# A change to a kernel

A Trainium2 kernel in raw Bass. Each change is traced through the code before it is run; then its result is given, and at the end why.

## The inputs

From the reference program:

~~~python
kernel_name = 'mk_seq_preln_d1_jaxref_r8_7d34bc'
_drawn_inputs = setup_inputs
def setup_inputs(seed: int=0):
    np.random.seed(seed)
    _w = jnp.asarray
    def _L0_attn_setup():
        import jax, jax.numpy as jnp
        import numpy as np
        key = jax.random.key(seed)
        k1, k2, k3 = jax.random.split(key, 3)
        N, S, D = (8, 256, 128)
        x = jax.random.normal(k1, (N, S, D), dtype=jnp.float32)
        std = np.sqrt(2.0 / D).astype(np.float32)
        w_lhs = jax.random.normal(k2, (1, 1, D), dtype=jnp.float32) * std
        w_rhs = jax.random.normal(k3, (1, 1, D), dtype=jnp.float32) * std
        return {'x': x, 'w_lhs': w_lhs, 'w_rhs': w_rhs}
    _L0_attn_in = _L0_attn_setup()
    def _L0_ffn_setup():
        import math
        import jax, jax.numpy as jnp
        import numpy as np
        TOP_K = 2
        _GELU_C = math.sqrt(2.0 / math.pi)
        def gelu_new(x):
            return 0.5 * x * (1.0 + jnp.tanh(_GELU_C * (x + 0.044715 * x * x * x)))
        key = jax.random.key(seed)
        ks = jax.random.split(key, 6)
        B, T, C, E, H = (2, 256, 128, 8, 512)
        s_in = 1.0 / math.sqrt(C)
        s_hid = 1.0 / math.sqrt(H)
        return {'x': jax.random.normal(ks[0], (B, T, C), dtype=jnp.float32), 'router_w': jax.random.normal(ks[1], (E, C), dtype=jnp.float32) * s_in, 'w_fc': jax.random.normal(ks[2], (E, C, H), dtype=jnp.float32) * s_in, 'b_fc': jax.random.normal(ks[3], (E, H), dtype=jnp.float32) * 0.02, 'w_proj': jax.random.normal(ks[4], (E, H, C), dtype=jnp.float32) * s_hid, 'b_proj': jax.random.normal(ks[5], (E, C), dtype=jnp.float32) * 0.02}
    _L0_ffn_in = _L0_ffn_setup()
    _d = {'L0_attn_x': _L0_attn_in['x'], 'L0_attn_w_lhs': _L0_attn_in['w_lhs'], 'L0_attn_w_rhs': _L0_attn_in['w_rhs'], 'L0_ffn_router_w': _L0_ffn_in['router_w'], 'L0_ffn_w_fc': _L0_ffn_in['w_fc'], 'L0_ffn_b_fc': _L0_ffn_in['b_fc'], 'L0_ffn_w_proj': _L0_ffn_in['w_proj'], 'L0_ffn_b_proj': _L0_ffn_in['b_proj']}
    _x0 = _d['L0_attn_x']
    _d['L0_attn_x'] = jax.random.normal(jax.random.fold_in(jax.random.key(seed), 1), (4, 1024, 128), dtype=_x0.dtype)
    del _x0
    return _d
def setup_inputs(seed=0):
    import zlib
    import numpy as np
    out = dict(_drawn_inputs(seed))
    spreads = {}
    factors = {'L0_ffn_b_fc': 6.116, 'L0_ffn_b_proj': 4.093}
    for name, (base, spread) in spreads.items():
        noise = np.random.default_rng([zlib.crc32(name.encode()), seed]).standard_normal(out[name].shape)
        drawn = base * np.exp(spread * noise) if base else spread * noise
        out[name] = jnp.asarray(drawn.astype(out[name].dtype))
    for name, factor in factors.items():
        out[name] = (out[name] * factor).astype(out[name].dtype)
    return out
~~~

## The kernel

This version passes the check below. Parts that the changes do not touch are left out, as marked.

~~~python
from contextlib import ExitStack
import concourse.bass as bass
from concourse import mybir
P = 128
F32 = mybir.dt.float32
F32R = mybir.dt.float32r
F16 = mybir.dt.float16
U32 = mybir.dt.uint32
I32 = mybir.dt.int32
ALU = mybir.AluOpType
ACT = mybir.ActivationFunctionType
AX_X = mybir.AxisListType.X
RMAX = bass.bass_isa.ReduceOp.max
EPS = 1e-5
TOP = 2.0 ** 14
def preln_attention_moe(nc, x, w_lhs, w_rhs, router_wT, w_fc, b_fc, w_proj, b_proj, out):
    NT = x.shape[1]
    D = x.shape[2]
    E = router_wT.shape[1]
    HID = w_fc.shape[2]
    HC = HID // P
    B = 4
    BT = NT // B
    S = BT * P
    N = NT * P
    K = 2
    ROW = D + 2
    H = 2
    W = H * P
    NB = 8
    NTILES = -(-((K * N + E * (W - 1)) // W) // NB) * NB
    EARLY = ((K * (N - S) - E * (W - 1)) // W) // NB * NB
    assert EARLY == 2 * NB
    NH = 4
    slots = nc.dram_tensor("slots", [E * N, ROW], F32, kind="Internal").ap()
    SPARE = K * N + E * W
    results = nc.dram_tensor("results", [SPARE + NTILES * W, D], F32, kind="Internal").ap()
    assert D == P and NT % (B * 8) == 0 and E == 8
    with ExitStack() as ctx:
        def sb(name, shape, dt):
            return ctx.enter_context(nc.sbuf_tensor(name, shape, dt))
        def sem(name):
            return ctx.enter_context(nc.semaphore(name))
        TU = BT // 2
        UNITS = 2 * B
        HALF = TU * P
        AUG = D + 1 + E
        RING = 12
        assert HALF == 512 and TU == 4
        res = sb("res", [P, NT, D], F32)
        h_all = sb("h_all", [P, 2 * BT * AUG], F32)
        h_aug = h_all[:, :].rearrange("p (a t c) -> p a t c", a=2, t=BT)
        hT_hi = sb("hT_hi", [P, 2, S], F32R)
        hT_lo = sb("hT_lo", [P, 2, S], F32R)
        q_hi = sb("q_hi", [P, 2, S], F32R)
        q_lo = sb("q_lo", [P, 2, S], F32R)
        prob = sb("prob", [P, RING * HALF], F32)
        probT = prob[:, :].rearrange("p (a n) -> p a n", a=RING)
        neg_piece = sb("neg_piece", [P, 2, TU, 2], F32)
        neg_max = sb("neg_max", [P, 2, TU], F32)
        neg_cols = sb("neg_cols", [P, TU, P], F32)
        neg_rows = sb("neg_rows", [P, HALF], F32R)
        ones_r = sb("ones_r", [P, P], F32R)
        inv_sum = sb("inv_sum", [P, 2, TU], F32)
# ... lines 65 to 82 left out
        h2 = sb("h2", [P, TU, D], F32)
        raw_fc = sb("raw_fc", [P, E * HID], F32)
        raw_proj = sb("raw_proj", [P, E * HID], F32)
        wfc_hi = sb("wfc_hi", [P, E, HID], F16)
        wfc_lo = sb("wfc_lo", [P, E, HID], F16)
        wpr = raw_proj[:, :].rearrange("p (e c d) -> p e c d", e=E, c=HC)
        slots_in = sb("slots_in", [P, NB * H * ROW], F32)
        bfc = sb("bfc", [P, E, HC], F32)
# ... lines 91 to 94 left out
        piece_peak = sb("piece_peak", [P, BT], F32)
        peak = sb("peak", [P, 1], F32)
        peaks = sb("peaks", [P, 1], F32)
        pow2 = sb("pow2", [P, 1], F32)
        scale_up = sb("scale_up", [P, 1], F32)
# ... lines 100 to 112 left out
        slot_f = sb("slot_f", [P, BT, K], F32)
        slot = sb("slot", [P, NT, K], I32)
        next_slot = sb("next_slot", [P, E], F32)
        row_id = sb("row_id", [P, NT, K], F32)
        before = sb("before", [P, P], F16)
        ones16 = sb("ones16", [P, P], F16)
        stage = sb("stage", [P, 2, BT, K, ROW], F32)
        empty = raw_fc[:, 0:E * H * ROW].rearrange("p (e h r) -> p e h r", e=E, h=H)
        region = sb("region", [P, E], F32)
        count = sb("count", [P, E], F32)
# ... lines 123 to 125 left out
        last_row = sb("last_row", [P, E], F32)
        tile_id = sb("tile_id", [P, NTILES], F32)
        past = sb("past", [P, NTILES, E], F32)
        first = sb("first", [P, E], F32)
        used = sb("used", [P, E], F32)
# ... lines 131 to 148 left out
        biased = h_all[:, NH * W:2 * NH * W].rearrange("p (a h d) -> p a h d", a=NH, h=H)
        hid = raw_fc[:, :].rearrange("p (a c n) -> p a c n", a=NH, c=HC)
        gated_all = prob[:, 0:NB * H * D].rearrange("p (a h d) -> p a h d", a=NB, h=H)
        gated = [[gated_all[:, a, h, :] for h in range(H)] for a in range(NB)]
        result_row = [sb(f"result_row{a}", [P, H], I32) for a in range(NB)]
        row_gate = sb("row_gate", [P, NB, H], F32)
        bank = [ctx.enter_context(nc.psum_tensor(f"bank{i}", [P, 512], F32)) for i in range(2)]
        sc_ps = ctx.enter_context(nc.psum_tensor("sc_ps", [P, 4, 512], F32))
        av_ps = ctx.enter_context(nc.psum_tensor("av_ps", [P, 2, 512], F32))
        att = av_ps[:, :, :].rearrange("p a (t c) -> p (a t) c", t=2)
        def rank_at(b):
            return bank[1][:, 0:(BT + 1) * E] if b + 1 < B else av_ps[:, 1, 256:256 + (BT + 1) * E]
# ... lines 161 to 197 left out
        inv_made = sem("inv_made")
        res_made = sem("res_made")
        lgpart_made = sem("lgpart_made")
        lg_made = sem("lg_made")
# ... lines 202 to 212 left out
        gate_exp = sem("gate_exp")
        taken_made = sem("taken_made")
        ranked = sem("ranked")
        ranks_made = sem("ranks_made")
        ranks_kept = sem("ranks_kept")
        slots_made = sem("slots_made")
        meta_made = sem("meta_made")
        peak_made = sem("peak_made")
        peaks_made = sem("peaks_made")
        scales_made = sem("scales_made")
        dve_chain = sem("dve_chain")
        waited_apart = sem("waited_apart")
        w_scaled = sem("w_scaled")
        w_split = sem("w_split")
        empty_made = sem("empty_made")
        emptied = sem("emptied")
        dispatched = [sem(f"dispatched{a}") for a in range(2)]
        table_made = sem("table_made")
        xs_in = [sem(f"xs_in{a}") for a in range(NB)]
        xT_made = sem("xT_made")
        first_turned = sem("first_turned")
        stepped = sem("stepped")
        gelu_done = sem("gelu_done")
        biased_made = sem("biased_made")
        gated_made = sem("gated_made")
        row_made = sem("row_made")
        returned = [sem(f"returned{a}") for a in range(NB)]
        results_in = [sem(f"results_in{b}") for b in range(B)]
        summed = sem("summed")
        added = sem("added")
        stored = sem("stored")
        block = ctx.enter_context(nc.Block())
        N_CONSTS = 20
        FIRST = [(r, c) for r in range(TU) for c in range(2)]
        SECOND = [(4, 0), (5, 0), (4, 1), (6, 0), (5, 1), (7, 0), (6, 1), (7, 1)]
        AGAIN = [(r, 1) for r in range(TU)]
        BLOCKS = FIRST + SECOND + AGAIN
        MAXES = len(FIRST) + len(SECOND)
        EXPS = 2 * BT
        def kept(r):
            return sc_ps[:, r % TU, :]
        def block_bank(n):
            r, c = BLOCKS[n]
            if n < len(FIRST):
                return kept(r) if c == 0 else bank[r % 2][:, :]
            if n < MAXES:
                return bank[(r + 1) % 2][:, :] if c == 0 else kept(r)
            return bank[1][:, :]
        def exp_bank(n):
            i = (n % BT) // 2
            if n % 2 == 0:
                return kept(i)
            return bank[(i + 1) % 2][:, :] if n < BT else bank[1][:, :]
        def exp_rows(n):
            i = (n % BT) // 2
            return (i, TU + i)[n % 2] if n < BT else (TU + i, i)[n % 2]
        SCORED_WITH = {9: 2, 11: 4, 13: 6}
        SCORED = [n for n in range(len(FIRST) + len(SECOND)) if n not in SCORED_WITH]
        SHIFTED = [n for n in range(2 * BT) if n not in (8, 11, 13)]
        GROUP = 4
        def scored_at(b, n):
            return len(SCORED) * b + SCORED.index(n) + 1
        def shifted_at(b, n):
            return len(SHIFTED) * b + sum(m < n for m in SHIFTED) + 1
        def attended_at(m):
            return m // GROUP + 1
        def maxed_at(b, n):
            return MAXES * b + n + 1
        def exp_at(b, n):
            return EXPS * b + n + 1
        def token_tile(u, t):
            return u * TU + t
        PIECES = BT
        def piece(i):
            return raw_fc[:, i * HID:(i + 1) * HID], wfc_hi[:, i, :], wfc_lo[:, i, :]
        def over(ap, n):
            return ap.unsqueeze(1).to_broadcast([P, n, E])
        def per(ap, n):
            return ap.unsqueeze(2).to_broadcast([P, n, E])
        def make_table(eng, link, settle, early, parts=(0, 1)):
            of = slice(0, EARLY) if early else slice(EARLY, NTILES)
            n = of.stop - of.start
            k_, e_, row, last = tile_id[:, of], of_expert[:, of], tile_row[:, of], tile_last[:, of]
            if 0 in parts:
                link(eng.tensor_tensor(count[:, :], next_slot[:, :], region[:, :], ALU.subtract))
                yield
                settle()
                link(eng.tensor_scalar(tiles[:, :], count[:, :], 0.0 if early else float(W - 1), None, ALU.add))
                yield
                settle()
                link(eng.tensor_copy(tiles_i[:, :], tiles[:, :]))
                yield
                settle()
                link(eng.tensor_scalar(tiles_i[:, :], tiles_i[:, :], W.bit_length() - 1, None, ALU.logical_shift_right))
                yield
                settle()
# ... lines 309 to 315 left out
                else:
                    link(eng.tensor_tensor(ends[0][:, :], tiles[:, :], used[:, :], ALU.subtract))
                    yield
                    settle()
                link(eng.tensor_scalar(last_row[:, :], count[:, :], float(-W), 0.0, ALU.add, ALU.max))
                yield
                settle()
                for i in range(3):
                    w = 1 << i
                    eng.tensor_copy(ends[i + 1][:, 0:w], ends[i][:, 0:w])
                    link(eng.tensor_tensor(ends[i + 1][:, w:E], ends[i][:, w:E], ends[i][:, 0:E - w], ALU.add))
                    yield
                    settle()
# ... lines 329 to 331 left out
            if 1 in parts:
# ... lines 333 to 388 left out
                settle()
                link(eng.scalar_tensor_tensor(out=row, in0=e_, scalar=float(N), in1=last, op0=ALU.mult, op1=ALU.add))
                yield
                settle()
# ... lines 393 to 396 left out
                settle()
                link(eng.tensor_reduce(turn_number[:, turns], digits[:, turns, :], AX_X, ALU.add))
                yield
                settle()
# ... lines 401 to 403 left out
                if early:
                    link(eng.tensor_scalar(offset[:, :], first[:, :], float(EARLY), None, ALU.min))
                    yield
                    settle()
                    link(eng.tensor_scalar(used[:, :], ends[3][:, :], float(EARLY), None, ALU.min))
                    yield
                    settle()
# ... lines 411 to 414 left out
        def wait_apart(eng, sem, value):
            eng.wait_ge(sem, value)
            eng.sem_inc(waited_apart, 1)
        def later(i, least=1):
            return not isinstance(i, int) or i >= least
        def run_tiles(eng, load_experts, step, lag, ahead, between):
            for first in range(0, EARLY, NB):
                load_experts(first)
                for a in range(NB):
                    step(first + a, a)
            between()
            last = NTILES // NB - ahead
            with eng.Fori(EARLY // NB, last) as i:
                load_experts(i * NB)
                for a in range(NB):
                    step(i * NB + a, a)
            for first in range(last * NB, NTILES, NB):
                load_experts(first)
                for a in range(NB):
                    step(first + a, a)
            load_experts(NTILES)
            for k in range(NTILES, NTILES + lag):
                step(k, k % NB)
        DIGIT = E.bit_length() - 1
        def no_experts(first):
            pass
        def expert_loader(engine, of):
            def load_digits(turn):
                return engine.value_load(turn_experts[0:1, bass.ds(turn, 1)], min_val=0, max_val=E ** NB - 1)
            def load_experts(first):
                if isinstance(first, int) and first == NTILES:
                    of.update({-3: of[NB - 3], -2: of[NB - 2], -1: of[NB - 1]})
                    return
                turn = first // NB
                if isinstance(first, int) and first == 0:
                    digits = {0: load_digits(turn)}
                else:
                    digits = {-1: load_digits(turn - 1), 0: load_digits(turn)}
                for place in range(-3 if -1 in digits else 0, NB):
                    of[place] = (digits[place // NB] >> (DIGIT * (place % NB))) & (E - 1)
            return load_experts
        def up_ps(a, c):
            return sc_ps[:, 2 * (a % 2) + c // 2, (c % 2) * W:(c % 2 + 1) * W]
        def tile_there(k):
            return not isinstance(k, int) or 0 <= k < NTILES
        def up_at(k):
            return k + 1
        def turned_at(k):
            return k - 1 if not isinstance(k, int) else max(k - 1, 1)
        def down_at(k):
            return k + 4 if not isinstance(k, int) else min(k + 4, NTILES + 2)
        @block.sync
        def _(sp):
            sp.dma_start(res[:, 0:TU, :], x[:, 0:TU, :]).then_inc(x0_in, 16)
            sp.dma_start(res[:, TU:BT, :], x[:, TU:BT, :]).then_inc(x_in[0], 16)
            sp.dma_start(w_d[:, 0:1], w_lhs).then_inc(w_in, 16)
            sp.dma_start(w_d[:, 1:2], w_rhs).then_inc(w_in, 16)
            sp.dma_start(rwT[:, :], router_wT).then_inc(rw_in, 16)
            for b in range(1, B):
                sp.dma_start(res[:, b * BT:(b + 1) * BT, :], x[:, b * BT:(b + 1) * BT, :]).then_inc(x_in[b], 16)
            sp.dma_start(bfc[:, :, :], b_fc).then_inc(small_in, 16)
            sp.dma_start(bpr[:, :, :], b_proj.unsqueeze(0).to_broadcast([P, E, D])).then_inc(small_in, 16)
            sp.dma_start(raw_fc[:, :], w_fc.rearrange("c e h -> c (e h)")).then_inc(wfc_in, 16)
            sp.dma_start(raw_proj[:, :], w_proj.rearrange("p e c d -> p (e c d)")).then_inc(wpr_in, 16)
            sp.wait_ge(emptied, 32)
            sp.wait_ge(dispatched[0], 16 * K * 2 * BT)
            sp.wait_ge(dispatched[1], 16 * K * BT)
            sp.wait_ge(w_split, PIECES)
            sp.wait_ge(table_made, 1)
            def all_dispatched():
                for a in range(2):
                    sp.wait_ge(dispatched[a], 16 * K * 2 * BT)
                sp.wait_ge(table_made, 2)
            def load(k, a):
                start = sp.value_load(tile_start[0:1, bass.ds(k, 1)], min_val=0, max_val=E * N - W)
                if later(k, NB):
                    if isinstance(k, int) and k < NB + 3:
                        sp.wait_ge(stepped, turned_at(k - NB))
                    sp.wait_ge(row_made, k - NB + 2)
                sp.dma_start(xs[a], slots[bass.ds(start, W), :].rearrange("(p h) r -> p h r", h=H)).then_inc(xs_in[a], 16)
            run_tiles(sp, no_experts, load, 0, 0, all_dispatched)
            for a in range(NB):
                sp.wait_ge(returned[a], 16 * H * NTILES // NB)
            both = results[0:K * N, :].rearrange("(t p k) d -> p t (k d)", p=P, k=K)
            for b in range(B):
                half = (raw_fc, raw_proj)[b // 2][:, :].rearrange("p (t x) -> p t x", x=K * D)
                sp.dma_start(half[:, (b % 2) * BT:(b % 2 + 1) * BT, :], both[:, b * BT:(b + 1) * BT, :]).then_inc(results_in[b], 16)
            for b in range(B):
                sp.wait_ge(added, b + 1)
                sp.dma_start(out[:, b * BT:(b + 1) * BT, :], res[:, b * BT:(b + 1) * BT, :]).then_inc(stored, 16)
            sp.wait_ge(stored, 16 * B)
        @block.gpsimd
        def _(pool):
            for m in (ident, ident16):
                pool.memset(m[:, :], 0.0).then_inc(consts, 1)
            pool.memset(minus_half[:, :], -0.5).then_inc(consts, 1)
            pool.iota(expert_id[:, :, :], pattern=[[0, BT], [1, E]], base=0, channel_multiplier=0,
                      allow_small_or_imprecise_dtypes=True).then_inc(consts, 1)
            pool.iota(region[:, :], pattern=[[N, E]], base=0, channel_multiplier=0,
                      allow_small_or_imprecise_dtypes=True).then_inc(consts, 1)
            pool.iota(next_slot[:, :], pattern=[[N, E]], base=0, channel_multiplier=0,
                      allow_small_or_imprecise_dtypes=True).then_inc(consts, 1)
            pool.iota(row_id[:, :, :], pattern=[[K * P, NT], [1, K]], base=0, channel_multiplier=K,
                      allow_small_or_imprecise_dtypes=True).then_inc(consts, 1)
            for of in (slice(0, EARLY), slice(EARLY, NTILES)):
                pool.iota(tile_id[:, of], pattern=[[1, of.stop - of.start]], base=0, channel_multiplier=0,
                          allow_small_or_imprecise_dtypes=True).then_inc(consts, 1)
            for a in range(NB):
                ins = pool.memset(digit[:, a:a + 1], float(E ** a))
            ins.then_inc(consts, 1)
            pool.iota(place[:, :], pattern=[[1, H]], base=0, channel_multiplier=H,
                      allow_small_or_imprecise_dtypes=True).then_inc(consts, 1)
            pool.iota(spare[:, :, :], pattern=[[W, NTILES], [1, H]], base=SPARE, channel_multiplier=H,
                      allow_small_or_imprecise_dtypes=True).then_inc(consts, 1)
            pool.memset(taken[:, BT:BT + 1, :], 0.0).then_inc(consts, 1)
            pool.memset(ones16[:, :], 1.0).then_inc(consts, 1)
            pool.memset(ones_r[:, :].bitcast(F32), 1.0).then_inc(consts, 1)
            pool.memset(neg_cols[:, :, :], 0.0).then_inc(consts, 1)
            pool.memset(h_aug[:, :, :, D:D + 1], 1.0).then_inc(consts, 1)
            pool.wait_ge(consts, N_CONSTS - 3)
            pool.affine_select(out=before[:, :], in_=ones16[:, :], compare_op=ALU.is_gt, fill=0.0,
                               base=0, pattern=[[1, P]], channel_multiplier=-1).then_inc(consts, 1)
            for m in (ident, ident16):
                pool.affine_select(out=m[:, :], in_=m[:, :], compare_op=ALU.not_equal, fill=1.0,
                                   base=0, pattern=[[-1, P]], channel_multiplier=1).then_inc(consts, 1)
            def scale(u):
                pool.wait_ge(moments_made, u + 1)
                if u >= 2:
                    pool.wait_ge(shift_made, u - 1)
                pool.tensor_scalar(neg_mean[:, u % 2, :], moments[:, u % 2, :, 0], -1.0, 1.0, ALU.mult, ALU.mult).then_inc(mean_turned, 1)
                pool.wait_ge(var_made, u + 1)
                if u >= 2:
                    pool.wait_ge(h_made, TU * (u - 1))
                    pool.wait_ge(spread_made, u - 1)
                pool.tensor_tensor(rstd[:, u % 2, :], var_eps[:, u % 4, :], minus_half[:, 0:TU], ALU.pow).then_inc(rstd_made, 1)
                pool.wait_ge(rstd_made, u + 1)
                pool.wait_ge(mean_turned, u + 1)
                pool.tensor_tensor(shift[:, u % 2, :], neg_mean[:, u % 2, :], rstd[:, u % 2, :], ALU.mult).then_inc(shift_made, 1)
            def scale_ln2(u):
                mine = rstd2[:, (u // 2) % 2, (u % 2) * TU:(u % 2 + 1) * TU]
                pool.wait_ge(ln2_moments, u + 1)
                pool.tensor_scalar(neg_mean2[:, u % 2, :], moments2[:, u % 2, :, 0], -1.0, 1.0, ALU.mult, ALU.mult).then_inc(ln2_mean, 1)
                pool.wait_ge(ln2_var, u + 1)
                if u >= 2:
                    pool.wait_ge(h2hi_made, TU * (u - 1))
                if u >= 4:
                    pool.wait_ge(gap_made, u // 2 - 1)
                pool.tensor_tensor(mine, var2[:, u % 2, :], minus_half[:, 0:TU], ALU.pow).then_inc(ln2_rstd, 1)
                pool.wait_ge(ln2_rstd, u + 1)
                pool.wait_ge(ln2_mean, u + 1)
                pool.tensor_tensor(shift2[:, u % 2, :], neg_mean2[:, u % 2, :], mine, ALU.mult).then_inc(ln2_shift, 1)
            def low_part(i):
                raw, hi, lo = piece(i)
                pool.wait_ge(w_scaled, i + 1)
                pool.tensor_tensor(lo, raw, hi, ALU.subtract).then_inc(w_split, 1)
            EMPTY_PIECES = -(-E * H * ROW // HID)
            def clear_empty():
                pool.wait_ge(w_split, EMPTY_PIECES)
                pool.memset(empty, 0.0).then_inc(empty_made, 1)
                pool.wait_ge(empty_made, 1)
                pool.iota(empty[:, :, :, D], pattern=[[W, E], [1, H]], base=K * N, channel_multiplier=H,
                          allow_small_or_imprecise_dtypes=True).then_inc(empty_made, 1)
            def store_empty(half):
                pool.wait_ge(empty_made, 2)
                first = slots.rearrange("(e n) r -> e n r", e=E)[:, 0:W, :].rearrange("e (p h) r -> p e (h r)", h=H)
                of = slice(half * E // 2, (half + 1) * E // 2)
                pool.dma_start(first[:, of, :], empty[:, of, :, :].rearrange("p e h r -> p e (h r)")).then_inc(emptied, 16)
            def dispatch(b, i):
                t, k = divmod(i, K)
                n = b * BT + t
                pool.wait_ge(h2lo_made, n + 1)
                pool.wait_ge(meta_made, b + 1)
                if n == 0:
                    pool.wait_ge(emptied, 32)
                pool.indirect_dma_start(out=slots[:, :], out_offset=bass.IndirectOffsetOnAxis(ap=slot[:, n, k:k + 1], axis=0),
                                        in_=stage[:, b % 2, t, k, :], in_offset=None).then_inc(dispatched[b % 2], 16)
            PACE_OWN = (11, 12, 13, 14, 15)
            PACE_MAX = (0, 2, 4)
            PACE_NEXT = (0, 1, 2, 3, 4, 5, 6, 7)
            SCATTERS = K * BT
            assert len(PACE_OWN) + len(PACE_MAX) + len(PACE_NEXT) == SCATTERS
            def dispatch_own(b):
                for i, n in enumerate(PACE_OWN):
                    pool.wait_ge(exp_made, exp_at(b + 1, n))
                    dispatch(b, i)
            def dispatch_max(b):
                for i, n in enumerate(PACE_MAX):
                    pool.wait_ge(max_made, maxed_at(b + 2, n))
                    dispatch(b, len(PACE_OWN) + i)
            def dispatch_next(b, part):
                for i, n in enumerate(PACE_NEXT):
                    if i // 4 == part:
                        pool.wait_ge(exp_made, exp_at(b + 2, n))
                        dispatch(b, len(PACE_OWN) + len(PACE_MAX) + i)
            for u in range(4):
                scale(u)
            for b in range(B):
                if b == 1:
                    for i in range(4):
                        low_part(i)
                if b >= 2:
                    dispatch_max(b - 2)
                    dispatch_next(b - 2, 0)
                if b >= 1:
                    scale_ln2(2 * b - 1)
                if b == 1:
                    for i in range(4, 8):
                        low_part(i)
                    clear_empty()
                    for half in range(2):
                        store_empty(half)
                if b >= 2:
                    dispatch_next(b - 2, 1)
                if b >= 1 and b + 1 < B:
                    dispatch_own(b - 1)
                if b == B - 1:
                    for i in range(SCATTERS // 2):
                        dispatch(b - 1, i)
                if b + 2 < B:
                    scale(2 * b + 4)
                    scale(2 * b + 5)
                scale_ln2(2 * b)
                if b == 0:
                    pool.wait_ge(peak_made, 1)
                    pool.partition_all_reduce(peaks[:, :], peak[:, :], P, RMAX).then_inc(peaks_made, 1)
            for i in range(SCATTERS // 2, SCATTERS):
                dispatch(B - 2, i)
            scale_ln2(2 * B - 1)
            def give_back(k, a):
                pool.wait_ge(row_made, k + 1)
                wait_apart(pool, gated_made, k + 1)
                for h in range(H):
                    pool.indirect_dma_start(out=results[:, :], out_offset=bass.IndirectOffsetOnAxis(ap=result_row[a][:, h:h + 1], axis=0),
                                            in_=gated[a][h], in_offset=None).then_inc(returned[a], 16)
            def step(k, a):
                if later(k, 4):
                    pool.wait_ge(stepped, up_at(k) if tile_there(k) else min(k + 1, NTILES + 2))
                    give_back(k - 4, (a - 4) % NB)
                if isinstance(k, int) and 4 <= k < 4 + BT:
                    for i in range(K):
                        dispatch(B - 1, K * (k - 4) + i)
            run_tiles(pool, no_experts, step, 4, 0, lambda: None)
        @block.scalar
        def _(act):
            def normalise(u, t):
                act.wait_ge(shift_made, u + 1)
                b = u // 2
                if b >= 2:
                    act.wait_ge(av_done, attended_at(EXPS * (b - 1) - 1))
                act.activation(h_aug[:, b % 2, (u % 2) * TU + t, 0:D], res[:, token_tile(u, t), :], ACT.Identity,
                               bias=shift[:, u % 2, t:t + 1], scale=rstd[:, u % 2, t:t + 1]).then_inc(h_made, 1)
            def high_parts(u):
                act.wait_ge(h_turned, u + 1)
                b = u // 2
                cols = slice((u % 2) * HALF, (u % 2 + 1) * HALF)
                src = bank[u % 2 if u < 2 else 0][:, :]
                act.activation(hT_hi[:, b % 2, cols], src, ACT.Copy).then_inc(hThi_made, 1)
                act.activation(q_hi[:, b % 2, cols], src, ACT.Copy, scale=w_d[:, 2:3]).then_inc(qhi_made, 1)
            def keep_rows(u):
                act.wait_ge(neg_turned, u + 1)
                act.activation(neg_rows[:, :], bank[0][:, :], ACT.Copy).then_inc(rows_made, 1)
            def exponent(b, n):
                m = EXPS * b + n
                act.wait_ge(shifted, shifted_at(b, n))
                if m >= RING:
                    act.wait_ge(av_done, attended_at(m - RING))
                act.activation(probT[:, m % RING, :], exp_bank(n), ACT.Exp).then_inc(exp_made, 1)
            def make_h2(u, t):
# ... lines 683 to 690 left out
                bias = shift2[:, u % 2, t:t + 1]
                act.activation(h2[:, t, :], res[:, n, :], ACT.Identity, bias=bias, scale=scale).then_inc(h2_made, 1)
                high = stage[:, b % 2, (u % 2) * TU + t, :, :].bitcast(F16)[:, :, 0:D]
                act.activation(high, res[:, n, :].unsqueeze(1).to_broadcast([P, K, D]), ACT.Identity,
                               bias=bias, scale=scale).then_inc(h2hi_made, 1)
            def gate_exps(b):
                act.wait_ge(gap_made, b + 1)
                if b >= 1:
                    act.wait_ge(slots_made, 4 * b)
                act.activation(gate2[:, :], gap[:, :], ACT.Exp).then_inc(gate_exp, 1)
            def split_weights(i):
                raw, hi, lo = piece(i)
                if i == 0:
                    act.wait_ge(scales_made, 1)
                act.activation(hi, raw, ACT.Copy, scale=scale_up[:, 0:1])
                act.activation(raw, raw, ACT.Copy, scale=scale_up[:, 0:1]).then_inc(w_scaled, 1)
# ... lines 707 to 714 left out
            for b in range(B):
# ... lines 716 to 722 left out
                for n in range(BT):
                    exponent(b, n)
                    if n in (1, 2, 3, 4) and b + 1 < B:
                        u, t = divmod(2 * (n - 1), TU)
                        normalise(2 * b + 2 + u, t)
                        normalise(2 * b + 2 + u, t + 1)
                    if n in (2, 3, 4, 5) and b == 1:
                        split_weights(2 + n)
                    if n >= BT - 2 and b >= 1:
                        for t in (0, 1) if n == BT - 2 else (2, 3):
                            make_h2(2 * b - 1, t)
# ... lines 734 to 736 left out
                for n in range(BT, EXPS):
                    if n == BT + 2 and b + 1 < B:
                        high_parts(2 * b + 2)
                    if n == BT + 5 and b + 1 < B:
# ... lines 741 to 746 left out
            def copy_xT(k, a):
                if isinstance(k, int) and k < 2:
                    act.wait_ge(first_turned, k + 1)
                else:
                    act.wait_ge(stepped, turned_at(k))
                act.activation(xT[:, a % NH, :], bank[a % 2][:, :].bitcast(F16)[:, 0:2 * W], ACT.Copy).then_inc(xT_made, 1)
            def gelu(k, a):
                e = expert[a]
                act.wait_ge(stepped, up_at(k))
                if later(k, NH):
                    act.wait_ge(stepped, down_at(k - NH))
                for c in range(HC):
                    ins = act.activation(hid[:, a % NH, c, :], up_ps(a, c), ACT.Gelu_apprx_tanh,
                                         bias=bfc[:, e, c:c + 1], scale=scale_down[:, 0:1])
                ins.then_inc(gelu_done, 1)
            def step(k, a):
                if tile_there(k + 2):
                    copy_xT(k + 2, (a + 2) % NB)
                if tile_there(k):
                    gelu(k, a)
# ... lines 767 to 775 left out
        def _(pe):
            pe.wait_ge(consts, N_CONSTS)
            def turn_h(u):
                b = u // 2
                o = bank[u % 2 if u < 2 else 0]
                for t in range(TU):
                    pe.wait_ge(h_made, token_tile(u, t) + 1)
                    mm = pe.transpose(o[:, t * P:(t + 1) * P], h_aug[:, b % 2, (u % 2) * TU + t, 0:D], ident[:, :])
                mm.then_inc(h_turned, 1)
            def parts_made(u):
                pe.wait_ge(hThi_made, u + 1)
                pe.wait_ge(qhi_made, u + 1)
                pe.wait_ge(hTlo_made, u + 1)
                pe.wait_ge(qlo_made, u + 1)
# ... lines 790 to 800 left out
            def turn_negs(u):
                pe.wait_ge(negs_made, u + 1)
                for t in range(TU):
                    mm = pe.transpose(bank[0][:, t * P:(t + 1) * P], neg_cols[:, t, :], ident[:, :])
                mm.then_inc(neg_turned, 1)
            def shift_scores(n):
                mm = pe.matmul(exp_bank(n), ones_r[:, :], neg_rows[:, :], start=False, stop=True, skip_group_check=True)
                if n in SHIFTED:
                    mm.then_inc(shifted, 1)
            def attend(b, n):
                m = EXPS * b + n
                pe.wait_ge(exp_made, m + 1)
                for t in range(TU):
                    mm = pe.matmul(att[:, t, 0:AUG], probT[:, m % RING, t * P:(t + 1) * P], h_aug[:, b % 2, exp_rows(n), :],
                                   start=(n % BT == 0 and t % 2 == 0), stop=(n % BT == BT - 1), skip_group_check=True)
                if m % GROUP == GROUP - 1:
                    mm.then_inc(av_done, 1)
            def route(b):
                pe.wait_ge(rwlo_made, 1)
                for t in range(BT):
                    rows = slice(t * P, (t + 1) * P)
                    o = bank[0][:, t * E:(t + 1) * E]
                    pe.matmul(o, hT_hi[:, b % 2, rows], rw_hi[:, :], start=True, stop=False, skip_group_check=True)
                    pe.matmul(o, hT_hi[:, b % 2, rows], rw_lo[:, :], start=False, stop=False, skip_group_check=True)
                    mm = pe.matmul(o, hT_lo[:, b % 2, rows], rw_hi[:, :], start=False, stop=True, skip_group_check=True)
                mm.then_inc(hrw_made, 1)
# ... lines 827 to 838 left out
            for b in range(B):
# ... lines 840 to 893 left out
                if b >= 1:
                    pe.wait_ge(res_made, 2 * b)
                    pe.wait_ge(lgpart_made, 2 * b)
                attend(b, 0)
# ... lines 898 to 946 left out
                shift_scores(14)
                pe.wait_ge(res_made, 2 * b + 1)
                pe.wait_ge(lgpart_made, 2 * b + 1)
                attend(b, 8)
# ... lines 951 to 994 left out
            def step(k, a):
                if isinstance(k, int) and k == 2:
                    rank_batch(B - 1)
                if tile_there(k + 2):
                    turn_slots(k + 2, (a + 2) % NB)
                if tile_there(k):
                    up(k, a)
                if later(k, 2):
                    down(k - 2, (a - 2) % NB, expert[a - 2], not tile_there(k))
# ... lines 1004 to 1010 left out
        def _(dve):
            def take_stats(u):
# ... lines 1013 to 1026 left out
                if u >= 4:
                    dve.wait_ge(rstd_made, u - 3)
                dve.tensor_scalar(var_eps[:, u % 4, :], moments[:, u % 2, :, 1], EPS, None, ALU.add).then_inc(var_made, 1)
            def take_spread(u):
                dve.wait_ge(var_made, u + 1)
                dve.wait_ge(rstd_made, u + 1)
                at = slice((u % 2) * TU, (u % 2 + 1) * TU)
                dve.tensor_tensor(spread[:, (u // 2) % 2, at], var_eps[:, u % 4, :], rstd[:, u % 2, :], ALU.mult).then_inc(spread_made, 1)
# ... lines 1035 to 1053 left out
            def link(ins):
                chain[0] += 1
                ins.then_inc(dve_chain, 1)
                dve.wait_ge(dve_chain, chain[0])
            def find_peaks(i):
                if i == 0:
                    dve.wait_ge(wfc_in, 16)
                dve.tensor_reduce(piece_peak[:, i:i + 1], piece(i)[0], AX_X, ALU.max,
                                  apply_absolute_value=True).then_inc(piece_peaks, 1)
            def join_peaks():
                dve.wait_ge(piece_peaks, PIECES)
                dve.tensor_reduce(peak[:, :], piece_peak[:, :], AX_X, ALU.max).then_inc(peak_made, 1)
            def find_scales():
                dve.wait_ge(peaks_made, 1)
                link(dve.tensor_scalar(peaks[:, :], peaks[:, :], 2.0 ** -90, 2.0 ** 100, ALU.max, ALU.min))
                link(dve.tensor_scalar(pow2[:, :].bitcast(U32), peaks[:, :].bitcast(U32), 0x7F800000, None, ALU.bitwise_and))
                link(dve.reciprocal(scale_up[:, :], pow2[:, :]))
                link(dve.tensor_scalar(scale_up[:, :], scale_up[:, :], TOP, None, ALU.mult))
                dve.sem_inc(scales_made, 1)
                link(dve.tensor_scalar(scale_down[:, :], pow2[:, :], 1.0 / TOP, None, ALU.mult))
            def row_max(b, n):
                r, c = BLOCKS[n]
                if n in SCORED_WITH:
                    dve.wait_ge(shifted, shifted_at(b, SCORED_WITH[n]))
                else:
                    dve.wait_ge(scored, scored_at(b, n))
                dve.tensor_reduce(neg_piece[:, r // TU, r % TU, c:c + 1], block_bank(n), AX_X, ALU.max, negate=True).then_inc(max_made, 1)
            def join_max(u):
                b, half = divmod(u, 2)
                dve.wait_ge(max_made, maxed_at(b, (7, 15)[half]))
                dve.tensor_reduce(neg_max[:, half, :], neg_piece[:, half, :, :], AX_X, ALU.min).then_inc(neg_chain, 1)
                dve.wait_ge(neg_chain, 2 * u + 1)
                if u >= 1:
                    dve.wait_ge(neg_turned, u)
                dve.tensor_copy(neg_cols[:, :, 0].bitcast(F32R), neg_max[:, half, :]).then_inc(neg_chain, 1)
                dve.wait_ge(neg_chain, 2 * u + 2)
                dve.tensor_tensor(neg_cols[:, :, 1], neg_max[:, half, :], neg_cols[:, :, 0], ALU.subtract).then_inc(negs_made, 1)
            def bc(ap, n=BT):
                return ap.unsqueeze(2).to_broadcast([P, n, E])
            def add_attention(u):
                b, half = divmod(u, 2)
                dve.wait_ge(av_done, attended_at(EXPS * b + (7, 15)[half]))
                dve.reciprocal(inv_sum[:, half, :], att[:, :, D]).then_inc(inv_made, 1)
                dve.wait_ge(inv_made, u + 1)
                for t in range(TU):
                    n = token_tile(u, t)
                    ins = dve.scalar_tensor_tensor(out=res[:, n, :], in0=att[:, t, 0:D], scalar=inv_sum[:, half, t:t + 1],
                                                   in1=res[:, n, :], op0=ALU.mult, op1=ALU.add)
                ins.then_inc(res_made, 1)
                dve.tensor_tensor(lg_part[:, :, :], att[:, :, D + 1:AUG], bc(inv_sum[:, half, :], TU), ALU.mult).then_inc(lgpart_made, 1)
            def add_logits(u):
                b, half = divmod(u, 2)
                dve.wait_ge(lgpart_made, u + 1)
                dve.wait_ge(xlogits_made, b + 1)
                at = slice(half * TU, (half + 1) * TU)
                dve.tensor_tensor(lg[:, at, :], lg_part[:, :, :], x_logits[:, b % 2, at, :], ALU.add).then_inc(lg_made, 1)
            def take_stats2(u):
                dve.wait_ge(res_made, u + 1)
                for t in range(TU):
                    ins = dve.bn_stats(stats2[:, u % 2, t, :], res[:, token_tile(u, t), :])
                ins.then_inc(ln2_stats, 1)
            def take_moments2(u):
# ... lines 1116 to 1122 left out
                if u >= 2:
                    dve.wait_ge(ln2_rstd, u - 1)
                dve.tensor_scalar(var2[:, u % 2, :], moments2[:, u % 2, :, 1], EPS, None, ALU.add).then_inc(ln2_var, 1)
            def split_h2(u, t):
                n = token_tile(u, t)
                b = u // 2
                dve.wait_ge(h2_made, n + 1)
                dve.wait_ge(h2hi_made, n + 1)
                part = stage[:, b % 2, (u % 2) * TU + t, :, :].bitcast(F16)
                dve.tensor_tensor(part[:, :, D:2 * D], h2[:, t, :].unsqueeze(1).to_broadcast([P, K, D]), part[:, :, 0:D], ALU.subtract).then_inc(h2lo_made, 1)
            done = [0]
            def route_link(ins):
                done[0] += 1
                ins.then_inc(route_chain, 1)
            def route_settle():
                dve.wait_ge(route_chain, done[0])
            def note(ins):
                chain[0] += 1
                ins.then_inc(dve_chain, 1)
            def settle():
                dve.wait_ge(dve_chain, chain[0])
            def picks(b):
# ... lines 1145 to 1170 left out
                route_settle()
                dve.tensor_tensor(taken[:, 0:BT, :], pick[0][:, :, :], pick[1][:, :, :], ALU.add).then_inc(taken_made, 1)
            def find_gap(b):
                route_link(dve.tensor_tensor(first_id[:, :], best[:, :, 1], best[:, :, 0], ALU.subtract))
                route_settle()
                dve.wait_ge(ln2_rstd, 2 * b + 2)
                if b >= 1:
                    dve.wait_ge(gate_exp, b)
                dve.tensor_tensor(gap[:, :], first_id[:, :], rstd2[:, b % 2, :], ALU.mult).then_inc(gap_made, 1)
            def keep_ranks(b):
                rank_ps = rank_at(b)
                dve.wait_ge(ranked, b + 1)
                dve.tensor_tensor(rank[:, :, :], rank_ps[:, 0:BT * E].rearrange("p (t e) -> p t e", e=E),
                                  next_slot[:, :].unsqueeze(1).to_broadcast([P, BT, E]), ALU.add).then_inc(ranks_made, 1)
                dve.wait_ge(ranks_made, b + 1)
                dve.tensor_tensor(next_slot[:, :], next_slot[:, :], rank_ps[:, BT * E:(BT + 1) * E], ALU.add).then_inc(ranks_kept, 1)
            def find_slots(b):
                at = slice(b * BT, (b + 1) * BT)
# ... lines 1189 to 1311 left out
            find_gap(B - 1)
            late_table = make_table(dve, note, settle, False)
            expert = {}
            def keep_rows(k, a):
                dve.wait_ge(xs_in[a], 16 * (k // NB + 1))
                if later(k, NB):
                    dve.wait_ge(returned[a], 16 * H * (k // NB))
                    dve.wait_ge(gated_made, k - NB + 1)
                dve.tensor_copy(row_gate[:, a, :], xs[a][:, :, D + 1])
                dve.tensor_tensor(result_row[a][:, :], xs[a][:, :, D], spare_row[:, k, :], ALU.max).then_inc(row_made, 1)
            def add_bias(k, a, of):
                e = of
                dve.wait_ge(stepped, down_at(k))
                o = av_ps[:, a % 2, 0:H * D].rearrange("p (h d) -> p h d", h=H)
                y = biased[:, a % NH, :, :]
                dve.tensor_tensor(y, o, bpr[:, bass.ds(e, 1), :].to_broadcast([P, H, D]), ALU.add).then_inc(biased_made, 1)
            def gate(k, a):
                dve.wait_ge(biased_made, k + 1)
                if later(k, NB):
                    dve.wait_ge(returned[a], 16 * H * (k // NB))
                for h in range(H):
                    ins = dve.tensor_scalar(gated[a][h], biased[:, a % NH, h, :], row_gate[:, a, h:h + 1], None, ALU.mult)
                ins.then_inc(gated_made, 1)
            def step(k, a):
                if isinstance(k, int) and k == 2:
                    keep_ranks(B - 1)
                    for t in range(TU):
                        split_h2(2 * B - 1, t)
                    find_slots(B - 1)
                if isinstance(k, int) and 3 <= k < 10:
                    for _ in range(6):
                        next(late_table, None)
                if isinstance(k, int) and k == 10:
                    for _ in late_table:
                        pass
                if tile_there(k):
                    keep_rows(k, a)
                if later(k, 3):
                    add_bias(k - 3, (a - 3) % NB, expert[a - 3])
                    gate(k - 3, (a - 3) % NB)
            run_tiles(dve, expert_loader(dve, expert), step, 3, 0, lambda: dve.wait_ge(table_made, 2))
            for b in range(B):
                r = res[:, b * BT:(b + 1) * BT, :]
                half = (raw_fc, raw_proj)[b // 2][:, :].rearrange("p (t k d) -> p t k d", k=K, d=D)
                both = half[:, (b % 2) * BT:(b % 2 + 1) * BT, :, :]
                dve.wait_ge(results_in[b], 16)
                dve.tensor_tensor(r, r, both[:, :, 0, :], ALU.add).then_inc(summed, 1)
                dve.wait_ge(summed, b + 1)
                dve.tensor_tensor(r, r, both[:, :, 1, :], ALU.add).then_inc(added, 1)
_INS = ['L0_attn_x', 'L0_attn_w_lhs', 'L0_attn_w_rhs', 'L0_ffn_router_w', 'L0_ffn_w_fc', 'L0_ffn_b_fc',
        'L0_ffn_w_proj', 'L0_ffn_b_proj']
def kernel(**inputs):
    import numpy as _np
    import concourse.bacc as _bacc
    from concourse import mybir as _mybir
    from concourse.bass_utils import run_bass_kernel_spmd as _run
    x, w_lhs, w_rhs, router_w, w_fc, b_fc, w_proj, b_proj = (_np.asarray(inputs[n]) for n in _INS)
    n_b, n_s, d = x.shape
    n_e, _, hid = w_fc.shape
    laid = {
        "x": x.reshape(n_b * n_s // 128, 128, d).transpose(1, 0, 2),
        "w_lhs": w_lhs.reshape(d, 1),
        "w_rhs": w_rhs.reshape(d, 1),
        "router_wT": router_w.T,
        "w_fc": w_fc.transpose(1, 0, 2),
        "b_fc": b_fc.reshape(n_e, hid // 128, 128).transpose(2, 0, 1),
        "w_proj": w_proj.reshape(n_e, hid // 128, 128, d).transpose(2, 0, 1, 3),
        "b_proj": b_proj,
    }
    nc = _bacc.Bacc("TRN2", target_bir_lowering=False, num_devices=1)
    arrays, args = {}, []
    for name, a in laid.items():
        a = _np.ascontiguousarray(a)
        arrays[f"in_{name}_dram"] = a
        args.append(nc.dram_tensor(f"in_{name}_dram", a.shape, _mybir.dt.from_np(a.dtype), kind="ExternalInput").ap())
    out = nc.dram_tensor("out_0_dram", laid["x"].shape, _mybir.dt.float32, kind="ExternalOutput").ap()
    preln_attention_moe(nc, *args, out)
    r = _run(nc, [arrays], core_ids=[0])
    got = r.results[0]["out_0_dram"]
    return _np.ascontiguousarray(got.transpose(1, 0, 2)).reshape(n_b, n_s, d)
~~~

## The check

Each version is built for the chip and then run in the instruction-level simulator with its race detector on. The run must end, and the outputs must be finite and agree with the reference within bounds. A version can fail by a data race, a semaphore race, a deadlock, NaN or inf, wrong values, a read of memory that it has not written, or a refusal by the build. The simulator fills memory that was never written with NaN and refuses most reads of bytes that still belong to an earlier tile.

## Change 1, to the kernel above

~~~diff
--- before.py
+++ after.py
@@ -34,7 +34,7 @@
     NH = 4
     slots = nc.dram_tensor("slots", [E * N, ROW], F32, kind="Internal").ap()
     SPARE = K * N + E * W
-    results = nc.dram_tensor("results", [SPARE + NTILES * W, D], F32, kind="Internal").ap()
+    out_rows = out.rearrange("p t d -> (p t) d")
     assert D == P and NT % (B * 8) == 0 and E == 8
     with ExitStack() as ctx:
         def sb(name, shape, dt):
@@ -237,10 +237,7 @@
         gated_made = sem("gated_made")
         row_made = sem("row_made")
         returned = [sem(f"returned{a}") for a in range(NB)]
-        results_in = [sem(f"results_in{b}") for b in range(B)]
-        summed = sem("summed")
-        added = sem("added")
-        stored = sem("stored")
+        out_laid = sem("out_laid")
         block = ctx.enter_context(nc.Block())
         N_CONSTS = 20
         FIRST = [(r, c) for r in range(TU) for c in range(2)]
@@ -476,6 +473,11 @@
             sp.dma_start(bpr[:, :, :], b_proj.unsqueeze(0).to_broadcast([P, E, D])).then_inc(small_in, 16)
             sp.dma_start(raw_fc[:, :], w_fc.rearrange("c e h -> c (e h)")).then_inc(wfc_in, 16)
             sp.dma_start(raw_proj[:, :], w_proj.rearrange("p e c d -> p (e c d)")).then_inc(wpr_in, 16)
+            def lay_out(b):
+                sp.wait_ge(res_made, 2 * b + 2)
+                sp.dma_start(out[:, b * BT:(b + 1) * BT, :], res[:, b * BT:(b + 1) * BT, :]).then_inc(out_laid, 16)
+            for b in range(B - 1):
+                lay_out(b)
             sp.wait_ge(emptied, 32)
             sp.wait_ge(dispatched[0], 16 * K * 2 * BT)
             sp.wait_ge(dispatched[1], 16 * K * BT)
@@ -486,6 +488,8 @@
                     sp.wait_ge(dispatched[a], 16 * K * 2 * BT)
                 sp.wait_ge(table_made, 2)
             def load(k, a):
+                if isinstance(k, int) and k == NB:
+                    lay_out(B - 1)
                 start = sp.value_load(tile_start[0:1, bass.ds(k, 1)], min_val=0, max_val=E * N - W)
                 if later(k, NB):
                     if isinstance(k, int) and k < NB + 3:
@@ -495,14 +499,6 @@
             run_tiles(sp, no_experts, load, 0, 0, all_dispatched)
             for a in range(NB):
                 sp.wait_ge(returned[a], 16 * H * NTILES // NB)
-            both = results[0:K * N, :].rearrange("(t p k) d -> p t (k d)", p=P, k=K)
-            for b in range(B):
-                half = (raw_fc, raw_proj)[b // 2][:, :].rearrange("p (t x) -> p t x", x=K * D)
-                sp.dma_start(half[:, (b % 2) * BT:(b % 2 + 1) * BT, :], both[:, b * BT:(b + 1) * BT, :]).then_inc(results_in[b], 16)
-            for b in range(B):
-                sp.wait_ge(added, b + 1)
-                sp.dma_start(out[:, b * BT:(b + 1) * BT, :], res[:, b * BT:(b + 1) * BT, :]).then_inc(stored, 16)
-            sp.wait_ge(stored, 16 * B)
         @block.gpsimd
         def _(pool):
             for m in (ident, ident16):
@@ -514,7 +510,7 @@
                       allow_small_or_imprecise_dtypes=True).then_inc(consts, 1)
             pool.iota(next_slot[:, :], pattern=[[N, E]], base=0, channel_multiplier=0,
                       allow_small_or_imprecise_dtypes=True).then_inc(consts, 1)
-            pool.iota(row_id[:, :, :], pattern=[[K * P, NT], [1, K]], base=0, channel_multiplier=K,
+            pool.iota(row_id[:, :, :], pattern=[[1, NT], [0, K]], base=0, channel_multiplier=NT,
                       allow_small_or_imprecise_dtypes=True).then_inc(consts, 1)
             for of in (slice(0, EARLY), slice(EARLY, NTILES)):
                 pool.iota(tile_id[:, of], pattern=[[1, of.stop - of.start]], base=0, channel_multiplier=0,
@@ -630,22 +626,27 @@
                 if b == B - 1:
                     for i in range(SCATTERS // 2):
                         dispatch(b - 1, i)
+                if b == 0:
+                    pool.wait_ge(peak_made, 1)
+                    pool.partition_all_reduce(peaks[:, :], peak[:, :], P, RMAX).then_inc(peaks_made, 1)
                 if b + 2 < B:
                     scale(2 * b + 4)
                     scale(2 * b + 5)
                 scale_ln2(2 * b)
-                if b == 0:
-                    pool.wait_ge(peak_made, 1)
-                    pool.partition_all_reduce(peaks[:, :], peak[:, :], P, RMAX).then_inc(peaks_made, 1)
             for i in range(SCATTERS // 2, SCATTERS):
                 dispatch(B - 2, i)
             scale_ln2(2 * B - 1)
             def give_back(k, a):
                 pool.wait_ge(row_made, k + 1)
                 wait_apart(pool, gated_made, k + 1)
+                if isinstance(k, int) and k == 0:
+                    pool.wait_ge(out_laid, 16 * B)
+                if later(k):
+                    wait_apart(pool, returned[(a - 1) % NB], 16 * H * (k // NB + (1 if a else 0)))
                 for h in range(H):
-                    pool.indirect_dma_start(out=results[:, :], out_offset=bass.IndirectOffsetOnAxis(ap=result_row[a][:, h:h + 1], axis=0),
-                                            in_=gated[a][h], in_offset=None).then_inc(returned[a], 16)
+                    pool.indirect_dma_start(out=out_rows, out_offset=bass.IndirectOffsetOnAxis(ap=result_row[a][:, h:h + 1], axis=0),
+                                            in_=gated[a][h], in_offset=None, bounds_check=N - 1, oob_is_err=False,
+                                            compute_op=ALU.add).then_inc(returned[a], 16)
             def step(k, a):
                 if later(k, 4):
                     pool.wait_ge(stepped, up_at(k) if tile_there(k) else min(k + 1, NTILES + 2))
@@ -1350,14 +1351,6 @@
                     add_bias(k - 3, (a - 3) % NB, expert[a - 3])
                     gate(k - 3, (a - 3) % NB)
             run_tiles(dve, expert_loader(dve, expert), step, 3, 0, lambda: dve.wait_ge(table_made, 2))
-            for b in range(B):
-                r = res[:, b * BT:(b + 1) * BT, :]
-                half = (raw_fc, raw_proj)[b // 2][:, :].rearrange("p (t k d) -> p t k d", k=K, d=D)
-                both = half[:, (b % 2) * BT:(b % 2 + 1) * BT, :, :]
-                dve.wait_ge(results_in[b], 16)
-                dve.tensor_tensor(r, r, both[:, :, 0, :], ALU.add).then_inc(summed, 1)
-                dve.wait_ge(summed, b + 1)
-                dve.tensor_tensor(r, r, both[:, :, 1, :], ALU.add).then_inc(added, 1)
 _INS = ['L0_attn_x', 'L0_attn_w_lhs', 'L0_attn_w_rhs', 'L0_ffn_router_w', 'L0_ffn_w_fc', 'L0_ffn_b_fc',
         'L0_ffn_w_proj', 'L0_ffn_b_proj']
 def kernel(**inputs):
~~~

### Trace

1. The diff, hunk by hunk.
 - `results` DRAM scratch goes; `out_rows = out.rearrange("p t d -> (p t) d")` arrives.
 - Semaphores `results_in`, `summed`, `added`, `stored` go; `out_laid` arrives.
 - SP gains `lay_out(b)`, DMA `res` to `out`, called for b = 0..2 before `sp.wait_ge(emptied, 32)`.
 - SP `load` calls `lay_out(B - 1)` at k == 8.
 - SP's final gather and store blocks go.
 - The `row_id` iota becomes `[[1, NT], [0, K]]`, multiplier NT.
 - On Pool the `peak_made` wait and `partition_all_reduce` move ahead of `scale(4)`, `scale(5)`, `scale_ln2(0)`.
 - `give_back` gains a wait on `out_laid`, a wait on the previous tile's `returned`, and scatters with `compute_op=ALU.add` and a bounds check into `out_rows`.
 - DVE's closing sums go.

2. Sizes. x is laid as [128, 32, 128]: NT = 32, N = 4096, K = 2, BT = 8, W = 256, E = 8. NTILES: (8192 + 2040)//256 = 39, and the negated floor gives 40, already a multiple of 8. EARLY: (6144 - 2040)//256 = 16. SPARE = 8192 + 2048 = 10240. SBUF use does not grow.

3. Do the new row ids name the right rows of `out`? `out_rows` row index is p*32 + t. The iota gives t + 32*p for both k. Row 0 is (p=0, t=0); p=127, t=31 gives 4095 = N - 1. They agree. The steps from `row_id` into `stage` are in the partly unseen `find_slots`; the consumer is printed, `tensor_tensor(result_row[a][:, :], xs[a][:, :, D], spare_row[:, k, :], ALU.max)`. Values up to 20479 are exact in fp32.

4. What becomes of rows that belong to no token? `clear_empty` writes ids from `base=K * N`, that is 8192 and up, and `spare` starts at 10240. Both exceed `bounds_check=N - 1` with `oob_is_err=False`, so they are dropped. Before, they needed scratch rows; now none exist, and none are needed. The tensor that held them has no remaining printed reader.

5. Can one token row be added twice by the same expert? `last_row` is `max(count - W, 0)`, so an expert's last tile starts back inside rows an earlier tile handled. A plain write of the same value would leave the row's value right; an add would not. The mask is `spare_row`, made in the left-out part of `make_table`. Printed evidence: `spare` has a private row for every place of every tile, and a separate `place` array of the position inside a tile exists, although `spare` already includes the position. A comparison on position inside the tile is what masking repeated rows needs; masking only whole unused tiles would not. The old scatters of neighbouring tiles were also unordered plain writes to `results`, consistent with repeats going to spare rows. The deciding lines are unseen, so this closes on inference, with some risk left.

6. Duplicates inside one DMA, and the pair of DMAs. The Trainium skill's DMA page says that a repeated index in one accumulating scatter keeps only one addend, and that an accumulate beside another access to the same bytes loses writes. A tile is one expert's; the picks are two per token into slots by expert, so within a tile each token appears once if the two picks differ (`picks` is partly left out). The DMAs for h = 0 and h = 1 take different slots of that tile, hence different rows. They need no order between them.

7. Across tiles. A token's second expert is in another tile, so k must follow k-1's landing. The wait is `returned[(a - 1) % NB] >= 16 * H * (k // NB + (1 if a else 0))`.
 - k=0: skipped by `later(k)`.
 - k=1, a=1: `returned[0]` >= 32, tile 0's two DMAs in full.
 - k=8, a=0: `returned[7]` >= 32, tile 7.
 - k=21, a=5: `returned[4]` >= 96, tiles 4, 12, 20.
 - k=39, a=7: `returned[6]` >= 160, tiles 6 through 38.
 Each value is the complete sum of everything issued on that semaphore so far, so no later increment can fill it early. The same page allows exactly this: the full increment means the data has landed. Chaining over k orders all tiles.

8. Loop expressions. In the Fori, Pool's step passes `k - 4` and `(a - 4) % NB`. For i=2, step a=1: k = 13, a = 5, k//8 = 1, wait `returned[4]` >= 64, tiles 4 and 12. Right. A floor division of a shifted register expression in a wait is already used by DVE's `gate(k - 3, ...)`. The extra `wait_apart` only raises `waited_apart`, which has no printed waiter.

9. Is the base of `out` in place before any add? Pool's `give_back(0)` waits `out_laid` >= 64, the sum of all four stores. `lay_out(b)` waits `res_made` >= 2b+2: 2, 4, 6, 8. `res_made` rises once per half batch on the last `scalar_tensor_tensor` of the four; VectorE's queue is strict FIFO per the Trainium skill's PSUM page. No printed instruction writes that part of `res` afterwards, since the DVE closing sums are gone. The value stored is x plus attention, the residual base the old sums started from.

10. Can the new waits form a cycle? SP at load(8) waits `res_made` 8 before anything from the expert phase. DVE reaches its tiles only after `find_gap(B-1)`, which waits `ln2_rstd` 8; that follows `scale_ln2(7)`, whose moments follow `take_stats2(7)` and `res_made` 8. So the condition is met by then. Loads 0..7 are issued without any `give_back`. Pool's `give_back(0)` then opens, dispatch of batch 3 follows in steps 4 to 11, and SP's `all_dispatched` comes only after load 15. `keep_rows(8)` wants `returned[0]` 32, from `give_back(0)`, which wants load(8)'s preceding store, not load(8)'s data. No cycle there.

11. The early SP stores: SP now stalls until `res_made` 6, then meets `emptied`, `dispatched`, `table_made`. Weight and input DMAs were issued earlier in the program, so no upstream work sits behind the stall.

12. The moved all-reduce. Pool now waits `peak_made` before `scale(4)`. Could DVE need scale(4), scale(5) or scale_ln2(0) before `join_peaks`? `find_peaks` itself waits only for `wfc_in`, and `join_peaks` for `piece_peaks`. `take_spread(4)` would need `rstd_made` 5, and `take_moments2` of later halves need Pool. DVE's call order lies in lines 1189 to 1311, unseen, so a deadlock is possible but no printed line forms one. The reverse direction is looser: `find_scales` waits `peaks_made`, now earlier.

13. Legality. Accumulation during DMA needs GpSimd per the Trainium skill; the call is on `pool`. Source and target are both fp32, so no cast. `out_rows` starts at offset zero and is contiguous, 128 floats per row.

14. Ending. SP waits `returned[a]` >= 16*2*5 = 160 for all eight, which covers every add; the `out_laid` stores are ordered before them through Pool. Dropping `stored` loses nothing.

15. Weighing. The riskiest new access is the read-modify-write scatter into `out`; it is closed by the `returned[(a - 1) % NB]` wait and `out_laid` >= 64. What remains rests on unseen lines: repeat masking (wrong values) and DVE order around `join_peaks` (hang). The forecast is a pass.

Verdict before the run: it passes the check (chance of passing: 77 in 100).

### Result

The version passed the check. It also gave the right result on a Trainium2 chip.

## Why change 1 passed

A near version deadlocked:

~~~text
DeadlockException: Deadlock detected!
simulate(): machine quiescent with 6 timeline(s) still parked — deadlock:
  Core 0: PL waits for SP, SP waits for DVE, DVE waits for PL.
  The program has branches, so an instruction said to be still to come may never run.
  Core 0: PL is stuck at I-990 (RegisterMove, just before kernel.py:646): out_laid (Sem197) is 48 and must be >= 64. SP I-311 (DMACopy, kernel.py:478) would add 16, but comes 2 instructions after I-8786, where SP is stuck.
[cut]
~~~

From that version to this one:

~~~diff
--- before.py
+++ after.py
@@ -485,9 +485,10 @@
             sp.wait_ge(table_made, 1)
             def all_dispatched():
-                lay_out(B - 1)
                 for a in range(2):
                     sp.wait_ge(dispatched[a], 16 * K * 2 * BT)
                 sp.wait_ge(table_made, 2)
             def load(k, a):
+                if isinstance(k, int) and k == NB:
+                    lay_out(B - 1)
                 start = sp.value_load(tile_start[0:1, bass.ds(k, 1)], min_val=0, max_val=E * N - W)
                 if later(k, NB):
~~~

The change could most easily have broken at the last base store. `give_back` at k = 0 waits `out_laid` for 16 * B = 64, so all four `lay_out` DMAs must be issued before SP needs anything that Pool's returns release.

Here `lay_out(B - 1)` runs at load 8, before that load's waits. It needs only `res_made` 8, which DVE reaches before its tiles. Loads 0 to 7 need no `give_back`.

In the near version that store opened `all_dispatched`, after load 15. Load 15 waits `row_made` for 15 - 8 + 2 = 9, so for `keep_rows` of tile 8. That waits `returned[0]` for 32, which only tile 0's two scatters raise, and Pool issues them after `out_laid` 64.

The message shows this ring: PL waits for SP, SP for DVE, DVE for PL. `out_laid` is 48, three stores, and the fourth, I-311, lies behind SP's parked I-8786. The message does not name what I-8786 waits for; load 15's `row_made` wait is likely.

The rule comes from the code: a store that opens Pool's returns must precede every SP wait that depends on them. The adds stay ordered by the wait on `returned[(a - 1) % NB]`; the DMA skill page requires the earlier accumulate's full completion count.

The trace in hindsight. The forecast was right. Step 10 decided it: `give_back(0)` "wants load(8)'s preceding store, not load(8)'s data". It did not run load 15, whose `row_made` 9 makes the later placement fatal, but the edge it named is the one that matters.

Step 2 is false in "the negated floor gives 40": 39 / 8 rounded up gives 5, and 5 * 8 = 40, so only the way to the value was wrong. The values in steps 7, 8 and 14 recount correctly.

Step 5 rested on a guess at the left-out mask of repeated rows; the right values support it for these inputs. Step 12 left DVE's call order open; the finished run settles that the moved all-reduce does not hang here. The picks doubted in step 6 gave right values too.

To carry over. When a new semaphore gates the returns that recycle buffers, find the first load whose wait depends on such a return, and check that every increment of the new semaphore is issued ahead of it on that queue.
